# A change to a kernel

A Trainium2 kernel in raw Bass for eight cores. Each change is traced through the code before it is run; then its result is given, and at the end why.

## The inputs

The reference program's inputs, by name, type and shape, before any split over the cores:

~~~text
x: float32 [4, 512, 512]
ctx_1024: float32 [4, 512, 256]
g_xattn: float32 [2]
g_ffn: float32 [2]
L0_xattn_Wq: float32 [128, 256]
L0_xattn_bq: float32 [128]
L0_xattn_Wk: float32 [128, 256]
L0_xattn_bk: float32 [128]
L0_ffn_w_gate_up: float32 [4096, 512]
L0_ffn_w_down: float32 [512, 2048]
L1_xattn_Wq: float32 [512, 2048]
L1_xattn_Wk: float32 [256, 2048]
L1_xattn_Wv: float32 [256, 2048]
L1_xattn_Wo: float32 [2048, 512]
L1_xattn_gq: float32 [128]
L1_xattn_gk: float32 [128]
L1_ffn_gate_w: float32 [512, 8]
L1_ffn_w1: float32 [8, 512, 256]
L1_ffn_b1: float32 [8, 256]
L1_ffn_w2: float32 [8, 256, 512]
L1_ffn_b2: float32 [8, 512]
L1_ffn_shared_w1: float32 [512, 512]
L1_ffn_shared_b1: float32 [512]
L1_ffn_shared_w2: float32 [512, 512]
L1_ffn_shared_b2: float32 [512]
~~~

## The kernel

This version passes the check below. Parts that the changes do not touch are left out, as marked.

~~~python
from contextlib import ExitStack
import numpy as np
from concourse import mybir
F32 = mybir.dt.float32
F32R = mybir.dt.float32r
ALU = mybir.AluOpType
ACT = mybir.ActivationFunctionType
AX_X = mybir.AxisListType.X
CORES = 8
P = 128
B, S, D = 4, 512, 512
N = B * S // CORES
HALVES = S // N
T = N // P
SC = S // P
DC = D // P
CC = 256 // P
INTER = 2048
GCOLS = 256
IC = GCOLS // P
SWIGLU_GROUPS = INTER // GCOLS
H, HD = 16, 128
PAIRS = H // 2
QUADS = H // 4
E = 8
EXPERT_GROUPS = E + 2
EPS = 1e-5
B2_ROWS = 64 + E + 1
TILE = 1024
COL_BQ, COL_BK, COL_GQ, COL_GK, COL_B1 = 4, 5, 6, 7, 8
NCOL = COL_B1 + EXPERT_GROUPS * IC
RAW_SLOTS, RING = 3, 4
WARM_UP, KEEP_WARM = 7, (6, 5)
SWIGLU_FILL = {
    ("u", 1): [("KT", 0, 0), ("KT", 0, 1)], ("d", 0): [("KT", 0, 2), ("KT", 0, 3)],
    ("g", 2): [("K", 1, 0), ("K", 1, 1)], ("u", 2): [("K", 1, 2), ("K", 1, 3)],
    ("u", 3): [("KT", 1, 0), ("KT", 1, 1)], ("d", 2): [("KT", 1, 2), ("KT", 1, 3)],
    ("g", 4): [("K", 2, 0), ("K", 2, 1)], ("u", 4): [("K", 2, 2), ("K", 2, 3)],
    ("u", 5): [("KT", 2, 0), ("KT", 2, 1)], ("d", 4): [("KT", 2, 2), ("KT", 2, 3)],
# ... lines 40 to 42 left out
SWIGLU_ORDER = []
# ... lines 44 to 46 left out
EVAC_ORDER = []
# ... lines 48 to 57 left out
HEAD_FILL = [[("V", 0, 0)], [("V", 0, 1), ("V", 0, 2)], [("V", 0, 3)], [("K", 0, t) for t in range(4)],
             [("V", 1, t) for t in range(4)]]
GAP_FILL = [("V", 2, t) for t in range(4)] + [("V", 3, t) for t in range(4)]
KV_TASKS = [x for x in sum(HEAD_FILL, []) + SWIGLU_ORDER + GAP_FILL if x[0] in ("K", "KT", "V")]
GAP_BANKS = [2, 3, 6, 7] + [2, 3, 6, 7, 3, 6, 7, 3]
KV_BANK = [0] + [2 + n % 2 for n in range(1, len(KV_TASKS) - len(GAP_BANKS))] + GAP_BANKS
OUT_FIRST = {h: [(h - 1, t) for t in range(T)] for h in range(1, H)}
for _h, _late in ((9, []), (10, []), (11, []), (12, []), (13, [(8, 1), (9, 1)]), (14, [(10, 1)]), (15, [(11, 1)])):
    OUT_FIRST[_h] = [(_h - 1, 0)] + _late
OUT_LAST = [(12, 1), (13, 1), (15, 0), (14, 1), (15, 1)]
OUT_ORDER = [x for h in range(1, H) for x in OUT_FIRST[h]] + OUT_LAST
QUERY_LEAD = 3
FIRST_RELEASES = {h: [("Wq", h // 2 + 1)] for h in range(1, 12, 2)}
SECOND_RELEASES = {h: [("Wo", h // 2 - 1)] for h in range(3, 10, 2)}
FIRST_RELEASES[14] = [("Wo", 4), ("Wq", 7)]
SECOND_RELEASES[15] = [("Wo", 5)]
ATTENTION_TILES = [("Wq", 1)] + [x for p in range(2, PAIRS) for x in (("Wq", p), ("Wo", p - 2))] + [
    ("Wo", PAIRS - 2), ("Wo", PAIRS - 1)]
EXPERT_TILES = [("w1", 0)] + [x for g in range(1, EXPERT_GROUPS) for x in (("w1", g), ("w2", g - 1))] + [
    ("w2", EXPERT_GROUPS - 1)]
LAST_PARTS = [(t, slice(0, D)) for t in range(T - 1)] + [(T - 1, slice(n * D // 2, (n + 1) * D // 2)) for n in range(2)]
SWIGLU_TILES = [(x[0], x[1]) for x in SWIGLU_ORDER if x[0] in "gud" or (x[0] in ("K", "V") and x[2] == 3)]
TILES = [("V", 0), ("K", 0), ("V", 1)] + SWIGLU_TILES + [("V", 2), ("Wq", 0), ("V", 3)] + ATTENTION_TILES + EXPERT_TILES
TILE_AT = {tile: i for i, tile in enumerate(TILES)}
LO_ON_VECTOR = [tile[0] in ("g", "d", "w2") or tile in (("V", 0), ("K", 1), ("K", 2), ("V", 2)) for tile in TILES]
def lo_count(i):
    return LO_ON_VECTOR[:i + 1].count(LO_ON_VECTOR[i])
def wo_count(h, t):
    return OUT_ORDER.index((h, t)) + 1
def kv_at(task):
    return KV_TASKS.index(task)
def kv_done(n):
    return KV_BANK[:n + 1].count(KV_BANK[n])
def kv_count(kind, task):
    return [x[0] for x in KV_TASKS[:kv_at(task) + 1]].count(kind)
def three(nc, out, a_hi, a_lo, b_hi, b_lo, first, last):
    nc.tensor.matmul(out, a_hi, b_hi, start=first, stop=False)
    nc.tensor.matmul(out, a_hi, b_lo, start=False, stop=False)
    return nc.tensor.matmul(out, a_lo, b_hi, start=False, stop=last)
def expert_parts(g):
    return LAST_PARTS if g == EXPERT_GROUPS - 1 else [(t, slice(0, D)) for t in range(T)]
def f32(ap):
    return ap.bitcast(F32)
def build(nc, x_in, ctx_in, wa_in, wkv_in, wb_in, wc_in, wd_in, cols_in, gate_in, b2_in, out):
    ctx = ExitStack()
    with ctx:
        def sb(name, shape, dt=F32):
            return ctx.enter_context(nc.sbuf_tensor(name, shape, dt))
        def sem(name):
            return ctx.enter_context(nc.semaphore(name))
        X = sb("X", [P, T, D])
        XN = sb("XN", [P, T, D])
        P32 = XN
        RAW = sb("RAW", [P, RAW_SLOTS, TILE])
        SQ = sb("SQ", [P, 512])
        IDENT = sb("IDENT", [P, P])
        COLS = sb("COLS", [P, NCOL])
        GATE_RAW = sb("GATE_RAW", [P, DC, E])
        B2_RAW = sb("B2_RAW", [B2_ROWS, D])
        TRI = sb("TRI", [P, E, E])
        TG = sb("TG", [P, 4])
        GQK = sb("GQK", [P, 1])
        ONE = sb("ONE", [P, 2])
        WARM = sb("WARM", [P, 2])
        ST = sb("ST", [P, T, 6])
        MV = sb("MV", [P, T, 2])
        VE = sb("VE", [P, T])
        RSTD = sb("RSTD", [P, T])
        NHALF = sb("NHALF", [P, 4 * SC])
        NMAX = sb("NMAX", [P, SC])
        SUMS = sb("SUMS", [P, SC])
        RSUM = sb("RSUM", [P, SC])
        NB = sb("NB", [P, T])
        SSK = sb("SSK", [P, SC, 4])
        RK = sb("RK", [P, SC, 4])
        VQ = sb("VQ", [P, 2 * T])
        SQ_Q = sb("SQ_Q", [P, 2 * HD])
        RQ = sb("RQ", [P, 2, 2, T])
        XTh = sb("XTh", [P, DC, N], F32R)
        XTl = sb("XTl", [P, DC, N], F32R)
        W_hi = sb("W_hi", [P, RING, TILE], F32R)
        W_lo = sb("W_lo", [P, RING, TILE], F32R)
        CP = sb("CTX_OR_PROBS", [P, 2, TILE], F32R)
        QH = sb("HIDDEN_OR_QUERIES", [P, 2, 512], F32R)
        KT = sb("KT", [P, H * 2 * S], F32R)
        V012 = sb("V012", [P, 3, 2, SC, 512], F32R)
        with nc.sbuf_tensor("WORK", [P, 4096], F32) as WORK:
            pass
        V3 = sb("V3", [P, 2, SC, 512], F32R)
        PS = ctx.enter_context(nc.psum_tensor("PS", [P, 8, 512], F32))
# ... lines 148 to 150 left out
        def keys(h):
            return KT[:, 2 * S * h:2 * S * h + S], KT[:, 2 * S * h + S:2 * S * (h + 1)]
        def values(q):
            v = V012[:, q] if q < 3 else V3
            return v[:, 0], v[:, 1]
# ... lines 156 to 161 left out
        ln_stat, ln_mv, ln_ve, ln_rstd, ln_xn, ln_tr, ln_hi, ln_lo = (
            sem("ln_" + n) for n in ("stat", "mv", "ve", "rstd", "xn", "tr", "hi", "lo"))
# ... lines 164 to 174 left out
        pv_mm, o_hi, o_lo, wo_mm, c_acc = (sem("c_" + n) for n in ("pv_mm", "o_hi", "o_lo", "wo_mm", "acc"))
        gate_ld, b2_zero, gate_hi, gate_lo, b2_hi, b2_lo, tri = (
            sem("d_" + n) for n in ("gate_ld", "b2_zero", "gate_hi", "gate_lo", "b2_hi", "b2_lo", "tri"))
        lgt_mm, lgt, lg_mm, lg, gate_exp, gate_step, gates, gt_mm, gt_hi, gt_lo = (
            sem("d_" + n) for n in ("lgt_mm", "lgt", "lg_mm", "lg", "gate_exp", "gate_step", "gates", "gt_mm", "gt_hi", "gt_lo"))
        e1_mm, e32, e_hi, e_lo, e2_mm, d_acc, stored = (
            sem("d_" + n) for n in ("e1_mm", "e32", "e_hi", "e_lo", "e2_mm", "acc", "stored"))
        def tile_source(tile):
            kind, k = tile
            if kind in ("K", "V"):
                return wkv_in[k, "KV".index(kind)]
            if kind in ("g", "u", "d"):
                return wb_in[k, "gud".index(kind)]
            if kind in ("Wq", "Wo"):
                return wc_in[k, ("Wq", "Wo").index(kind)]
            return wd_in[k, ("w1", "w2").index(kind)]
        def tile_done(tile):
            kind, k = tile
            return {"K": (kv_mm, 0), "V": (kv_mm, 0), "g": (g_mm, k + 1), "u": (u_mm, k + 1), "d": (d_mm, T * (k + 1)),
                    "Wq": (q_mm, 2 * k + 2), "Wo": (wo_mm, max(wo_count(2 * k + j, t) for j in range(2) for t in range(T)) if kind == "Wo" else 0), "w1": (e1_mm, IC * (k + 1)),
                    "w2": (e2_mm, T * (k + 1))}[kind] if kind not in ("K", "V") else (kv_mm, kv_at((kind, k, 3)) + 1)
        def raw_of(i):
            slot = (i + 2) % RAW_SLOTS
            return slot, (i + 2) // RAW_SLOTS + (slot > 0)
        def parts(tile):
            slot = TILE_AT[tile] % RING
            return W_hi[:, slot, :], W_lo[:, slot, :]
        def wait_tile(pe, tile):
            i = TILE_AT[tile]
            pe.wait_ge(w_lo[LO_ON_VECTOR[i]], lo_count(i))
        def tile_hi(act, i):
            slot, loads = raw_of(i)
            act.wait_ge(raw_ld[slot], 16 * loads)
            if i >= RING:
                act.wait_ge(*tile_done(TILES[i - RING]))
            nc.scalar.activation(W_hi[:, i % RING, :], RAW[:, slot, :], ACT.Copy).then_inc(w_hi, 1)
        def tile_lo(eng, ops, i):
            eng.wait_ge(w_hi, i + 1)
            ops.tensor_tensor(W_lo[:, i % RING, :], RAW[:, raw_of(i)[0], :], f32(W_hi[:, i % RING, :]),
                              ALU.subtract).then_inc(w_lo[LO_ON_VECTOR[i]], 1)
        def lo_after(eng, ops, tile):
            i = TILE_AT[tile] + RING
            if i < len(TILES) and LO_ON_VECTOR[i] == (ops is nc.vector):
                tile_lo(eng, ops, i)
        def tile_after(act, tile):
            i = TILE_AT[tile] + RING
            if i < len(TILES):
                tile_hi(act, i)
        LN_BANKS = [[0, 1], [4, 5], [4, 5], [4, 5]]
        def ln_stats(dve, k, t):
            nc.vector.bn_stats(ST[:, t, :], X[:, t, :]).then_inc(ln_stat, 1)
            dve.wait_ge(ln_stat, T * k + t + 1)
            nc.vector.bn_aggr(MV[:, t, :], ST[:, t, :]).then_inc(ln_mv, 1)
        def ln_rsqrt(pool, k):
            for t in range(T):
                pool.wait_ge(ln_mv, T * k + t + 1)
                nc.gpsimd.tensor_scalar(VE[:, t:t + 1], MV[:, t, 1:2], EPS, None, ALU.add).then_inc(ln_ve, 1)
                pool.wait_ge(ln_ve, T * k + t + 1)
                nc.gpsimd.tensor_tensor(RSTD[:, t:t + 1], VE[:, t:t + 1], NHALF[:, 0:1], ALU.pow).then_inc(ln_rstd, 1)
        def ln_scale(dve, k, t):
            dve.wait_ge(ln_rstd, T * k + t + 1)
            nc.vector.tensor_scalar(XN[:, t, :], X[:, t, :], MV[:, t, 0:1], RSTD[:, t:t + 1], ALU.subtract,
                                    ALU.mult).then_inc(ln_xn, 1)
        def ln_transpose(pe, k, t):
            pe.wait_ge(ln_xn, T * k + t + 1)
            for c in range(DC):
                last = nc.tensor.transpose(PS[:, LN_BANKS[k][t], c * P:(c + 1) * P], XN[:, t, c * P:(c + 1) * P], IDENT[:, :])
            last.then_inc(ln_tr, 1)
        def ln_tile(k, t):
            rows = slice(t * P, (t + 1) * P)
            return PS[:, LN_BANKS[k][t], :].rearrange("p (c n) -> p c n", c=DC), XTh[:, :, rows], XTl[:, :, rows]
        def ln_hi_part(act, k, t):
            bank, hi, _ = ln_tile(k, t)
            act.wait_ge(ln_tr, T * k + t + 1)
            nc.scalar.activation(hi, bank, ACT.Copy).then_inc(ln_hi, 1)
        def ln_lo_part(dve, k, t):
            bank, hi, lo = ln_tile(k, t)
            dve.wait_ge(ln_hi, T * k + t + 1)
            nc.vector.tensor_tensor(lo, bank, f32(hi), ALU.subtract).then_inc(ln_lo, 1)
        def kv_tensor(pe, task):
            kind, q, t = task
            n = kv_at(task)
            bank = KV_BANK[n]
            if n in (1, 2):
                pe.wait_ge(a_qk_lo, 2)
            if kv_done(n) > 1:
                pe.wait_ge(kv_free[bank], kv_done(n) - 1)
            if kind == "KT":
                for c in range(SC):
                    pe.wait_ge(k_norm, SC * q + c + 1)
                    last = nc.tensor.transpose(PS[:, bank, c * P:(c + 1) * P], K32[:, c, t * HD:(t + 1) * HD], IDENT[:, :])
            else:
                wait_tile(pe, (kind, q))
                wh, wl = parts((kind, q))
                for c in range(CC):
                    rows = slice(t * P, (t + 1) * P)
                    last = three(nc, PS[:, bank, :], CTh[:, c, rows], CTl[:, c, rows], wh[:, c * 512:(c + 1) * 512],
                                 wl[:, c * 512:(c + 1) * 512], c == 0, c == CC - 1)
            last.then_inc(kv_mm, 1)
        def kv_scalar(act, task):
            kind, q, t = task
            n = kv_at(task)
            act.wait_ge(kv_mm, n + 1)
            bank = PS[:, KV_BANK[n], :]
            if kind == "K":
                nc.scalar.activation(K32[:, t, :], bank, ACT.Copy).then_inc(kv_free[KV_BANK[n]], 1)
            elif kind == "KT":
                nc.scalar.activation(keys(4 * q + t)[0], bank, ACT.Copy, scale=GQK[:, 0:1]).then_inc(kt_hi, 1)
            else:
                nc.scalar.activation(values(q)[0][:, t, :], bank, ACT.Copy).then_inc(v_hi, 1)
        def k_square(act, q, t):
            at = kv_at(("K", q, t))
            act.wait_ge(kv_free[KV_BANK[at]], kv_done(at))
            if q or t:
                act.wait_ge(k_sum, SC * q + t)
            nc.scalar.activation(SQ[:, :], K32[:, t, :], ACT.Square).then_inc(k_pow, 1)
        def kv_vector(dve, task):
            kind, q, t = task
            n = kv_at(task)
            bank = PS[:, KV_BANK[n], :]
            if kind == "K":
                dve.wait_ge(k_pow, SC * q + t + 1)
                if q:
                    dve.wait_ge(k_rms, SC * (q - 1) + t + 1)
                nc.vector.tensor_reduce(SSK[:, t, :], SQ.rearrange("p (h d) -> p h d", h=4), AX_X, ALU.add).then_inc(k_sum, 1)
            elif kind == "KT":
                kh, kl = keys(4 * q + t)
                dve.wait_ge(kt_hi, kv_count("KT", task))
                nc.vector.scalar_tensor_tensor(kl, bank, GQK[:, 0:1], f32(kh), ALU.mult, ALU.subtract).then_inc(
                    kv_free[KV_BANK[n]], 1)
            else:
                vh, vl = values(q)
                dve.wait_ge(v_hi, kv_count("V", task))
                nc.vector.tensor_tensor(vl[:, t, :], bank, f32(vh[:, t, :]), ALU.subtract).then_inc(kv_free[KV_BANK[n]], 1)
        def k_scale(pool, q, t):
            n = SC * q + t + 1
            pool.wait_ge(k_sum, n)
            nc.gpsimd.tensor_scalar(SSK[:, t, :], SSK[:, t, :], HD * EPS, None, ALU.add).then_inc(k_eps, 1)
            pool.wait_ge(k_eps, n)
            nc.gpsimd.tensor_tensor(RK[:, t, :], SSK[:, t, :], NHALF[:, 0:4], ALU.pow).then_inc(k_rms, 1)
            pool.wait_ge(k_rms, n)
            k = K32[:, t, :].rearrange("p (h d) -> p h d", h=4)
            nc.gpsimd.tensor_tensor(k, k, RK[:, t, :].unsqueeze(2).to_broadcast([P, 4, HD]), ALU.mult).then_inc(k_norm, 1)
# ... lines 318 to 324 left out
        SIL = WORK[:, 0:512]
        Hh, Hl = (QH[:, k, :].rearrange("p (i n) -> p i n", i=IC) for k in range(2))
        Qh, Ql = (QH[:, k, :].rearrange("p (h n) -> p h n", h=2) for k in range(2))
        def head_parts(h):
            at = 2 * S * h
            return KT[:, at:at + N], KT[:, at + N:at + 2 * N]
        EH = [[KT[:, 2048 * s + 512 * k:2048 * s + 512 * (k + 1)].rearrange("p (i n) -> p i n", i=IC) for k in range(2)]
# ... lines 332 to 336 left out
        def expert_bank(g, n):
            return E2_BANK[g % 2] + n if n < T else E2_BANK[1 - g % 2]
        BIAS = [COLS[:, COL_BQ:COL_BQ + 1], COLS[:, COL_BK:COL_BK + 1]]
        A_QK_BANK = [2, 3]
        GATE_BANK, UP_BANK = [6, 4], [7, 5]
        Q_BANK, O_BANK, S_BANK, T_BANK = 2, 3, 4, 6
        LG_BANK, GT_BANK, E1_BANK, E2_BANK = 0, 1, [2, 3], [4, 6]
        Q32 = SQ
        LOG = SQ[:, 0:16].rearrange("p (t e) -> p t e", t=T)
        RANK = SQ[:, 16:32].rearrange("p (t e) -> p t e", t=T)
        GATES = SQ[:, 192:384].rearrange("p (t k e) -> p t k e", t=T, k=3)
        GS = SQ[:, 50:66].rearrange("p (t e) -> p t e", t=T)
        LGT = XN[0:E, 1, 0:N]
        LMAX, GSUM = SQ[:, 66:68], SQ[:, 68:70]
        CMP, CEQ = (SQ[:, 192 + 128 * k:320 + 128 * k].rearrange("p (t e j) -> p t e j", t=T, e=E) for k in range(2))
        with nc.Block() as block:
            @block.sync
            def _(sp):
                sp.dma_start(RAW[:, 1, 0:512], wa_in).then_inc(raw_ld[1], 16)
# ... lines 356 to 372 left out
                for n, (t, part) in enumerate(LAST_PARTS):
                    sp.wait_ge(d_acc, T * (EXPERT_GROUPS - 1) + n + 1)
                    sp.dma_start(out[t * P:(t + 1) * P, part], X[:, t, part]).then_inc(stored, 16)
                sp.wait_ge(stored, 16 * len(LAST_PARTS))
            @block.gpsimd
# ... lines 378 to 390 left out
                def tile_after(tile):
                    lo_after(pool, nc.gpsimd, tile)
                def query_rms(p):
                    pool.wait_ge(q_sq, T * (p + 1))
                    nc.gpsimd.tensor_scalar(VQ[:, :], VQ[:, :], HD * EPS, None, ALU.add).then_inc(vq, 1)
                    pool.wait_ge(vq, p + 1)
                    if p >= 2:
                        pool.wait_ge(c_exp, T * 2 * (p - 1))
                    nc.gpsimd.tensor_tensor(RQ[:, p % 2].rearrange("p h t -> p (h t)"), VQ[:, :], NHALF[:, 0:2 * T],
                                            ALU.pow).then_inc(rq, 1)
# ... lines 401 to 432 left out
            def _(act):
# ... lines 434 to 474 left out
                def hidden_hi(g):
                    act.wait_ge(h32, g + 1)
                    if g:
                        act.wait_ge(d_mm, T * g)
                    nc.scalar.activation(QH[:, 0, :], PS[:, UP_BANK[g % 2], :], ACT.Copy).then_inc(h_hi, 1)
# ... lines 480 to 498 left out
                def copy_queries(p, t):
                    act.wait_ge(q_mm, T * p + t + 1)
                    if p:
                        act.wait_ge(qt_mm, p)
                    pair = slice(t * 2 * HD, (t + 1) * 2 * HD)
                    nc.scalar.activation(Q32[:, pair], PS[:, Q_BANK, pair], ACT.Copy).then_inc(q_cp, 1)
                def square_queries(p, t):
                    act.wait_ge(q_cp, T * p + t + 1)
                    if p or t:
                        act.wait_ge(q_sq, T * p + t)
                    pair = slice(t * 2 * HD, (t + 1) * 2 * HD)
                    nc.scalar.activation(SQ_Q[:, :], Q32[:, pair], ACT.Square).then_inc(q_pow, 1)
                def split_queries(p):
                    act.wait_ge(qt_mm, p + 1)
                    if p:
                        act.wait_ge(s_mm, T * 2 * p)
                    nc.scalar.activation(QH[:, 0, :], PS[:, Q_BANK, :], ACT.Copy).then_inc(q_hi, 1)
                def exps(h, t):
                    act.wait_ge(c_nb, T * h + t + 1)
                    nc.scalar.activation(PS[:, S_BANK + t, :], PS[:, S_BANK + t, :], ACT.Exp, bias=NB[:, t:t + 1],
                                         scale=RQ[:, h // 2 % 2, h % 2, t:t + 1],
                                         accum_out=SUMS[:, t:t + 1]).then_inc(c_exp, 1)
                def head_hi(h):
                    act.wait_ge(pv_mm, h + 1)
                    nc.scalar.activation(head_parts(h)[0], PS[:, O_BANK, 0:N], ACT.Copy).then_inc(o_hi, 1)
                for task in GAP_FILL[:3]:
                    kv_scalar(act, task)
                for t in range(T):
                    ln_hi_part(act, 2, t)
                kv_scalar(act, GAP_FILL[3])
                tile_after(act, ("V", 2))
# ... lines 530 to 544 left out
                for h in range(H):
                    if h:
                        head_hi(h - 1)
                    for j in range(2):
                        act.wait_ge(c_t_mm, 2 * h + j + 1)
                        if h and j == 0:
                            act.wait_ge(pv_mm, h)
                        nc.scalar.activation(CP[:, 0, 512 * j:512 * (j + 1)], PS[:, T_BANK + j, :], ACT.Copy).then_inc(c_t_hi, 1)
                    for tile in FIRST_RELEASES.get(h, []):
                        tile_after(act, tile)
# ... lines 555 to 570 left out
                        split_queries(h // 2 + 1)
                    if h == 8:
                        act.wait_ge(gate_ld, 64)
                        act.wait_ge(s_mm, T * 7)
                        nc.scalar.activation(GWh, GATE_RAW[:, :, :], ACT.Copy).then_inc(gate_hi, 1)
                        nc.scalar.activation(B2, B2_RAW[:, :], ACT.Copy).then_inc(b2_hi, 1)
                head_hi(H - 1)
                act.wait_ge(warm, 2)
                nc.scalar.activation(WARM[:, 0:1], ONE[:, 0:1], ACT.Gelu).then_inc(warm, 1)
                tile_after(act, ("Wo", PAIRS - 2))
                def expert_hi(g):
                    act.wait_ge(e32, IC * (g + 1))
                    if g >= 2:
                        act.wait_ge(e2_mm, T * (g - 1))
                    nc.scalar.activation(EH[g % 2][0].rearrange("p i n -> p (i n)"), E32[g % 2], ACT.Copy).then_inc(e_hi, 1)
                for t in range(T):
                    ln_hi_part(act, 3, t)
                tile_after(act, ("Wo", PAIRS - 1))
                act.wait_ge(lgt_mm, 1)
                nc.scalar.activation(LGT, PS[0:E, GT_BANK, 0:N], ACT.Copy).then_inc(lgt, 1)
                for g in range(EXPERT_GROUPS):
                    if g >= 2:
                        act.wait_ge(e_lo, g - 1)
                    for i in range(IC):
                        act.wait_ge(e1_mm, IC * g + i + 1)
                        if i == 0:
                            act.wait_ge(e1_mm, IC * g + IC)
                        b1 = COL_B1 + IC * g + i
                        nc.scalar.activation(E32[g % 2][:, i * N:(i + 1) * N], PS[:, E1_BANK[g % 2], i * N:(i + 1) * N], ACT.Gelu,
                                             bias=COLS[:, b1:b1 + 1]).then_inc(e32, 1)
                    expert_hi(g)
                    tile_after(act, ("w1", g))
                    if g == 1:
                        act.wait_ge(lg, 1)
                        nc.scalar.activation(LOG, LOG, ACT.Exp).then_inc(gate_exp, 1)
                    if g == 3:
                        act.wait_ge(gt_mm, 1)
                        nc.scalar.activation(GT, PS[0:B2_ROWS, GT_BANK, 0:N], ACT.Copy).then_inc(gt_hi, 1)
                    if g:
                        tile_after(act, ("w2", g - 1))
            @block.vector
            def _(dve):
# ... lines 613 to 615 left out
                nc.vector.tensor_tensor(WAl.rearrange("p c n -> p (c n)"), RAW[:, 1, 0:512],
                                        f32(WAh.rearrange("p c n -> p (c n)")), ALU.subtract).then_inc(wa_lo, 1)
                for c in range(CC):
                    dve.wait_ge(ctx_hi, c + 1)
                    nc.vector.tensor_tensor(CTl[:, c, :], RAW[:, 0, c * S:(c + 1) * S], f32(CTh[:, c, :]),
                                            ALU.subtract).then_inc(ctx_lo, 1)
                dve.wait_ge(x_ld, 16)
                for t in range(T):
# ... lines 624 to 626 left out
                nc.vector.tensor_scalar(GQK[:, :], COLS[:, COL_GQ:COL_GQ + 1], COLS[:, COL_GK:COL_GK + 1], float(np.sqrt(HD)),
                                        ALU.mult, ALU.mult).then_inc(gqk_done, 1)
                for j in range(2):
                    dve.wait_ge(a_qk_hi, j + 1)
# ... lines 631 to 654 left out
                def residual(t, done, value, gate, acc):
                    dve.wait_ge(done, value)
                    nc.vector.scalar_tensor_tensor(X[:, t, :], PS[:, t, :], TG[:, gate:gate + 1], X[:, t, :], ALU.mult,
                                                   ALU.add).then_inc(acc, 1)
# ... lines 659 to 675 left out
                def hidden_lo(g):
                    dve.wait_ge(h_hi, g + 1)
                    nc.vector.tensor_tensor(QH[:, 1, :], PS[:, UP_BANK[g % 2], :], f32(QH[:, 0, :]), ALU.subtract).then_inc(h_lo, 1)
# ... lines 679 to 710 left out
                def query_sums(p, t):
                    n = T * p + t
                    dve.wait_ge(q_pow, n + 1)
                    if p and t == 0:
                        dve.wait_ge(rq, p)
                    nc.vector.tensor_reduce(VQ.rearrange("p (j t) -> p t j", j=2)[:, t, :],
                                            SQ_Q.rearrange("p (j d) -> p j d", j=2), AX_X, ALU.add).then_inc(q_sq, 1)
                def queries_lo(p):
                    dve.wait_ge(q_hi, p + 1)
                    nc.vector.tensor_tensor(QH[:, 1, :], PS[:, Q_BANK, :], f32(QH[:, 0, :]), ALU.subtract).then_inc(q_lo, 1)
                def maximum(h, t):
                    n = T * h + t + 1
                    dve.wait_ge(s_mm, n)
                    nc.vector.tensor_reduce(NMAX[:, t:t + 1], PS[:, S_BANK + t, :], AX_X, ALU.max, negate=True).then_inc(c_max, 1)
                    dve.wait_ge(c_max, n)
                    if t == 0:
                        dve.wait_ge(rq, h // 2 + 1)
                    if h:
                        dve.wait_ge(c_exp, n - T)
                    nc.vector.tensor_scalar(NB[:, t:t + 1], NMAX[:, t:t + 1], RQ[:, h // 2 % 2, h % 2, t:t + 1], None,
                                            ALU.mult).then_inc(c_nb, 1)
                def normalise(h):
                    for t in range(T):
                        n = T * h + t + 1
                        dve.wait_ge(c_exp, n)
                        nc.vector.reciprocal(RSUM[:, t:t + 1], SUMS[:, t:t + 1]).then_inc(c_rsum, 1)
                        dve.wait_ge(c_rsum, n)
                        if h and t == 0:
                            dve.wait_ge(c_t_mm, 2 * h)
                        nc.vector.tensor_scalar(P32[:, t, :], PS[:, S_BANK + t, :], RSUM[:, t:t + 1], None, ALU.mult).then_inc(c_nrm, 1)
                def probs_lo(h, j):
                    half = slice(512 * j, 512 * (j + 1))
                    dve.wait_ge(c_t_hi, 2 * h + j + 1)
                    nc.vector.tensor_tensor(CP[:, 1, half], PS[:, T_BANK + j, :], f32(CP[:, 0, half]),
                                            ALU.subtract).then_inc(c_t_lo, 1)
                def head_lo(h):
                    dve.wait_ge(o_hi, h + 1)
                    hi, lo = head_parts(h)
                    nc.vector.tensor_tensor(lo, PS[:, O_BANK, 0:N], f32(hi), ALU.subtract).then_inc(o_lo, 1)
                query_sums(0, 0)
                kv_vector(dve, GAP_FILL[4])
                query_sums(0, 1)
                queries_lo(0)
                kv_vector(dve, GAP_FILL[5])
                kv_vector(dve, GAP_FILL[6])
# ... lines 756 to 760 left out
                for h in range(H):
# ... lines 762 to 773 left out
                        queries_lo(h // 2 + 1)
                    if h == 8:
                        dve.wait_ge(gate_hi, 1)
                        nc.vector.tensor_tensor(GWl, GATE_RAW[:, :, :], f32(GWh), ALU.subtract).then_inc(gate_lo, 1)
                        dve.wait_ge(b2_hi, 1)
                        nc.vector.tensor_tensor(B2[B2_LO], B2_RAW[B2_LO, :], f32(B2[B2_LO]), ALU.subtract).then_inc(b2_lo, 1)
                head_lo(H - 1)
                for t in range(T):
                    residual(t, wo_mm, wo_count(H - 1, t), 2, c_acc)
                    if t:
                        ln_scale(dve, 3, t - 1)
                    dve.wait_ge(c_acc, t + 1)
                    ln_stats(dve, 3, t)
                ln_scale(dve, 3, T - 1)
                for t in range(T):
                    ln_lo_part(dve, 3, t)
                lo_after(dve, nc.vector, ("Wo", PAIRS - 2))
                steps = [0]
                def step(ins):
                    steps[0] += 1
                    ins.then_inc(gate_step, 1)
                    dve.wait_ge(gate_step, steps[0])
                def rank_logits():
                    dve.wait_ge(lg_mm, 1)
                    dve.wait_ge(tri, 2)
                    step(nc.vector.tensor_copy(LOG.rearrange("p t e -> p (t e)"), PS[:, LG_BANK, 0:T * E]))
# ... lines 800 to 807 left out
                    nc.vector.tensor_scalar(RANK, RANK, 1.5, None, ALU.is_lt)
                    nc.vector.tensor_tensor(LOG, LOG, LMAX.unsqueeze(2).to_broadcast([P, T, E]), ALU.subtract).then_inc(lg, 1)
                def gate_weights():
                    dve.wait_ge(gate_exp, 1)
                    step(nc.vector.tensor_tensor(RANK, LOG, RANK, ALU.mult))
                    step(nc.vector.memset(GATES, 0.0))
                    step(nc.vector.tensor_reduce(GSUM, RANK, AX_X, ALU.add))
                    step(nc.vector.reciprocal(LMAX, GSUM))
                    nc.vector.memset(GATES[:, :, :, E:E + 1], 1.0)
                    thrice = [P, T, 3, E]
                    step(nc.vector.tensor_tensor(GATES[:, :, :, 0:E], RANK.unsqueeze(2).to_broadcast(thrice),
                                                 LMAX.unsqueeze(2).unsqueeze(3).to_broadcast(thrice), ALU.mult))
                    step(nc.vector.tensor_scalar(GS, GATES[:, :, 0, 0:E], TG[:, 3:4], None, ALU.mult))
                    nc.vector.tensor_copy(GSUM, LMAX).then_inc(gates, 1)
                def expert_lo(g):
                    dve.wait_ge(e_hi, g + 1)
                    nc.vector.tensor_tensor(EH[g % 2][1].rearrange("p i n -> p (i n)"), E32[g % 2],
                                            f32(EH[g % 2][0].rearrange("p i n -> p (i n)")), ALU.subtract).then_inc(e_lo, 1)
                def add_expert(g):
                    for n, (t, part) in enumerate(expert_parts(g)):
                        dve.wait_ge(e2_mm, T * g + n + 1)
                        if g:
                            dve.wait_ge(d_acc, T * (g - 1) + t + 1)
                        gate = TG[:, 3:4] if g in (0, EXPERT_GROUPS - 1) else GS[:, t, g - 1:g]
                        nc.vector.scalar_tensor_tensor(X[:, t, part], PS[:, expert_bank(g, n), part], gate, X[:, t, part],
                                                       ALU.mult, ALU.add).then_inc(d_acc, 1)
# ... lines 834 to 848 left out
            def _(pe):
                def keep_warm(products, bank):
                    for _ in range(products):
                        nc.tensor.matmul(PS[:, bank, 0:P], IDENT[:, :], IDENT[:, :], start=True, stop=True)
# ... lines 853 to 937 left out
                def queries_t(p):
                    pe.wait_ge(q_cp, T * (p + 1))
                    for j in range(2):
                        for t in range(T):
                            last = nc.tensor.transpose(PS[:, Q_BANK, j * N + t * P:j * N + (t + 1) * P],
                                                       Q32[:, (2 * t + j) * HD:(2 * t + j + 1) * HD], IDENT[:, :])
                    last.then_inc(qt_mm, 1)
                def scores(h):
                    kh, kl = keys(h)
                    pe.wait_ge(q_lo, h // 2 + 1)
                    for t in range(T):
                        if h:
                            pe.wait_ge(c_nrm, T * (h - 1) + t + 1)
                        rows = slice(t * P, (t + 1) * P)
                        three(nc, PS[:, S_BANK + t, :], Qh[:, h % 2, rows], Ql[:, h % 2, rows], kh, kl, True, True).then_inc(s_mm, 1)
                def probs_t(h):
                    for j in range(2):
                        if h:
                            pe.wait_ge(c_t_lo, 2 * (h - 1) + j + 1)
                        for c in range(2):
                            for t in range(T):
                                if j == 0:
                                    pe.wait_ge(c_nrm, T * h + t + 1)
                                last = nc.tensor.transpose(PS[:, T_BANK + j, c * N + t * P:c * N + (t + 1) * P],
                                                           P32[:, t, (2 * j + c) * P:(2 * j + c + 1) * P], IDENT[:, :])
                        last.then_inc(c_t_mm, 1)
                def heads_out(h):
                    vh, vl = values(h // 4)
                    d = slice(h % 4 * HD, (h % 4 + 1) * HD)
                    if h:
                        pe.wait_ge(o_lo, h)
                    else:
                        pe.wait_ge(kv_free[O_BANK], KV_BANK.count(O_BANK))
                    for c in range(SC):
                        pe.wait_ge(c_t_lo, 2 * h + c // 2 + 1)
                        last = three(nc, PS[:, O_BANK, 0:N], vh[:, c, d], vl[:, c, d], PTh[:, c, :], PTl[:, c, :], c == 0,
                                     c == SC - 1)
                    last.then_inc(pv_mm, 1)
                def out_product(h, t):
                    wait_tile(pe, ("Wo", h // 2))
                    wh, wl = parts(("Wo", h // 2))
                    w = slice(h % 2 * D, (h % 2 + 1) * D)
                    pe.wait_ge(o_lo, h + 1)
                    rows = slice(t * P, (t + 1) * P)
                    hi, lo = head_parts(h)
                    three(nc, PS[:, t, :], hi[:, rows], lo[:, rows], wh[:, w], wl[:, w], h == 0, h == H - 1).then_inc(wo_mm, 1)
                for task in GAP_FILL[:3]:
                    kv_tensor(pe, task)
                for t in range(T):
                    ln_transpose(pe, 2, t)
                kv_tensor(pe, GAP_FILL[3])
                pe.wait_ge(kv_free[Q_BANK], KV_BANK.count(Q_BANK))
                for t in range(T):
                    pe.wait_ge(ln_lo, T * 2 + t + 1)
                    queries(0, t)
                    kv_tensor(pe, GAP_FILL[4 + t])
# ... lines 994 to 996 left out
                kv_tensor(pe, GAP_FILL[7])
                queries(1, 0)
                for bank in (T_BANK, T_BANK + 1):
                    pe.wait_ge(kv_free[bank], KV_BANK.count(bank))
                pe.wait_ge(b_acc, T)
                for h in range(H):
                    probs_t(h)
                    if h + 1 < H:
                        scores(h + 1)
                    if h + QUERY_LEAD < H:
                        queries((h + QUERY_LEAD) // 2, (h + 1) % 2)
                    for product in OUT_FIRST.get(h, []):
                        out_product(*product)
# ... lines 1010 to 1012 left out
                for product in OUT_LAST:
                    out_product(*product)
                def expert_in(g):
                    wait_tile(pe, ("w1", g))
                    if g >= 2:
                        pe.wait_ge(e32, IC * (g - 1))
                    wh, wl = parts(("w1", g))
                    for i in range(IC):
                        for c in range(DC):
                            w = slice(c * GCOLS + i * P, c * GCOLS + (i + 1) * P)
                            last = three(nc, PS[:, E1_BANK[g % 2], i * N:(i + 1) * N], wh[:, w], wl[:, w], XTh[:, c, :],
                                         XTl[:, c, :], c == 0, c == DC - 1)
                        last.then_inc(e1_mm, 1)
                def expert_out(g):
                    last_g = g == EXPERT_GROUPS - 1
                    wait_tile(pe, ("w2", g))
                    pe.wait_ge(e_lo, g + 1)
                    wh, wl = parts(("w2", g))
                    hh, hl = EH[g % 2]
                    for n, (t, part) in enumerate(expert_parts(g)):
                        rows = slice(t * P, (t + 1) * P)
                        if n >= T:
                            pe.wait_ge(d_acc, T * g)
                        elif g >= 2:
                            pe.wait_ge(d_acc, T * (g - 2) + t + 1)
                        for i in range(IC):
                            w = slice(i * D + part.start, i * D + part.stop)
                            last = three(nc, PS[:, expert_bank(g, n), part], hh[:, i, rows], hl[:, i, rows], wh[:, w], wl[:, w],
                                         i == 0, i == IC - 1 and not last_g)
                        if last_g:
                            last = nc.tensor.matmul(PS[:, expert_bank(g, n), part], GT[:, rows], B2[:, part], start=False, stop=True)
                        last.then_inc(e2_mm, 1)
                for t in range(T):
                    keep_warm(KEEP_WARM[t], Q_BANK)
                    ln_transpose(pe, 3, t)
                pe.wait_ge(gate_lo, 1)
                pe.wait_ge(c_acc, T)
                for t in range(T):
                    rows = slice(t * P, (t + 1) * P)
                    pe.wait_ge(ln_lo, T * 3 + t + 1)
                    for c in range(DC):
                        last = three(nc, PS[0:E, GT_BANK, rows], GWh[:, c, :], GWl[:, c, :], XTh[:, c, rows], XTl[:, c, rows],
                                     c == 0, c == DC - 1)
                last.then_inc(lgt_mm, 1)
                expert_in(0)
                pe.wait_ge(lgt, 1)
                for t in range(T):
                    last = nc.tensor.transpose(PS[:, LG_BANK, t * E:(t + 1) * E], LGT[:, t * P:(t + 1) * P], IDENT[0:E, 0:E])
                last.then_inc(lg_mm, 1)
                for g in range(1, EXPERT_GROUPS):
                    expert_in(g)
                    if g == 3:
                        pe.wait_ge(gates, 1)
                        for t in range(T):
                            last = nc.tensor.transpose(PS[0:B2_ROWS, GT_BANK, t * P:(t + 1) * P],
                                                       GATES[:, t].rearrange("p k e -> p (k e)")[:, 0:B2_ROWS], IDENT[:, :])
                        last.then_inc(gt_mm, 1)
                    expert_out(g - 1)
# ... lines 1071 to 1075 left out
    def chunks(w, n):
        return w.reshape(n, P, -1).transpose(1, 0, 2).reshape(P, -1)
# ... lines 1078 to 1088 left out
    w1, w2, b1 = ([shared[0], *experts, shared[1]] for experts, shared in (
        (a["L1_ffn_w1"], [a["L1_ffn_shared_w1"][:, s] for s in halves]),
        (a["L1_ffn_w2"], [a["L1_ffn_shared_w2"][s] for s in halves]),
        (a["L1_ffn_b1"], [a["L1_ffn_shared_b1"][s] for s in halves])))
# ... lines 1093 to 1102 left out
def kernel(**inputs):
    import concourse.bacc as bacc
    from concourse.bass_utils import run_bass_kernel_spmd
    nc = bacc.Bacc("TRN2", target_bir_lowering=False, num_devices=CORES)
    cores = layout(inputs)
    args = [nc.dram_tensor(k, v.shape, mybir.dt.from_np(v.dtype), kind="ExternalInput").ap() for k, v in cores[0].items()]
    out = nc.dram_tensor("out", (N, D), F32, kind="ExternalOutput").ap()
    build(nc, *args, out)
    results = run_bass_kernel_spmd(nc, cores, core_ids=list(range(CORES))).results
    return np.concatenate([r["out"] for r in results]).reshape(B, S, D)
~~~

## The check

Each version is built for the chip and then run in the instruction-level simulator with its race detector on. The run must end, and the outputs must be finite and agree with the reference within bounds. A version can fail by a data race, a semaphore race, a deadlock, NaN or inf, wrong values, a read of memory that it has not written, or a refusal by the build. The simulator fills memory that was never written with NaN and refuses most reads of bytes that still belong to an earlier tile.

## Change 1, to the kernel above

~~~diff
--- before.py
+++ after.py
@@ -30,7 +30,7 @@
 COL_BQ, COL_BK, COL_GQ, COL_GK, COL_B1 = 4, 5, 6, 7, 8
 NCOL = COL_B1 + EXPERT_GROUPS * IC
 RAW_SLOTS, RING = 3, 4
-WARM_UP, KEEP_WARM = 7, (6, 5)
+WARM_UP, KEEP_WARM = 7, (7, 1)
 SWIGLU_FILL = {
     ("u", 1): [("KT", 0, 0), ("KT", 0, 1)], ("d", 0): [("KT", 0, 2), ("KT", 0, 3)],
     ("g", 2): [("K", 1, 0), ("K", 1, 1)], ("u", 2): [("K", 1, 2), ("K", 1, 3)],
@@ -64,8 +64,8 @@
 OUT_FIRST = {h: [(h - 1, t) for t in range(T)] for h in range(1, H)}
 for _h, _late in ((9, []), (10, []), (11, []), (12, []), (13, [(8, 1), (9, 1)]), (14, [(10, 1)]), (15, [(11, 1)])):
     OUT_FIRST[_h] = [(_h - 1, 0)] + _late
-OUT_LAST = [(12, 1), (13, 1), (15, 0), (14, 1), (15, 1)]
-OUT_ORDER = [x for h in range(1, H) for x in OUT_FIRST[h]] + OUT_LAST
+OUT_EARLY, OUT_LAST = [(13, 1)], [(12, 1), (15, 0), (14, 1), (15, 1)]
+OUT_ORDER = [x for h in range(1, H - 1) for x in OUT_FIRST[h]] + OUT_EARLY + OUT_FIRST[H - 1] + OUT_LAST
 QUERY_LEAD = 3
 FIRST_RELEASES = {h: [("Wq", h // 2 + 1)] for h in range(1, 12, 2)}
 SECOND_RELEASES = {h: [("Wo", h // 2 - 1)] for h in range(3, 10, 2)}
@@ -221,6 +221,7 @@
             if i < len(TILES):
                 tile_hi(act, i)
         LN_BANKS = [[0, 1], [4, 5], [4, 5], [4, 5]]
+        HALF_BANKS = [5, 6]
         def ln_stats(dve, k, t):
             nc.vector.bn_stats(ST[:, t, :], X[:, t, :]).then_inc(ln_stat, 1)
             dve.wait_ge(ln_stat, T * k + t + 1)
@@ -250,6 +251,28 @@
         def ln_lo_part(dve, k, t):
             bank, hi, lo = ln_tile(k, t)
             dve.wait_ge(ln_hi, T * k + t + 1)
+            nc.vector.tensor_tensor(lo, bank, f32(hi), ALU.subtract).then_inc(ln_lo, 1)
+        def ln_scale_half(dve, n):
+            part = slice(n * 2 * P, (n + 1) * 2 * P)
+            dve.wait_ge(ln_rstd, T * 4)
+            nc.vector.tensor_scalar(XN[:, 1, part], X[:, 1, part], MV[:, 1, 0:1], RSTD[:, 1:2], ALU.subtract,
+                                    ALU.mult).then_inc(ln_xn, 1)
+        def ln_transpose_half(pe, n):
+            pe.wait_ge(ln_xn, T * 3 + 2 + n)
+            for c in (2 * n, 2 * n + 1):
+                last = nc.tensor.transpose(PS[:, HALF_BANKS[n], c * P:(c + 1) * P], XN[:, 1, c * P:(c + 1) * P], IDENT[:, :])
+            last.then_inc(ln_tr, 1)
+        def ln_half(n):
+            cs, rows = slice(2 * n, 2 * n + 2), slice(P, 2 * P)
+            bank = PS[:, HALF_BANKS[n], :].rearrange("p (c n) -> p c n", c=DC)
+            return bank[:, cs], XTh[:, cs, rows], XTl[:, cs, rows]
+        def ln_hi_half(act, n):
+            bank, hi, _ = ln_half(n)
+            act.wait_ge(ln_tr, T * 3 + 2 + n)
+            nc.scalar.activation(hi, bank, ACT.Copy).then_inc(ln_hi, 1)
+        def ln_lo_half(dve, n):
+            bank, hi, lo = ln_half(n)
+            dve.wait_ge(ln_hi, T * 3 + 2 + n)
             nc.vector.tensor_tensor(lo, bank, f32(hi), ALU.subtract).then_inc(ln_lo, 1)
         def kv_tensor(pe, task):
             kind, q, t = task
@@ -518,9 +541,9 @@
                     nc.scalar.activation(PS[:, S_BANK + t, :], PS[:, S_BANK + t, :], ACT.Exp, bias=NB[:, t:t + 1],
                                          scale=RQ[:, h // 2 % 2, h % 2, t:t + 1],
                                          accum_out=SUMS[:, t:t + 1]).then_inc(c_exp, 1)
-                def head_hi(h):
+                def head_hi(h, rows=slice(0, N)):
                     act.wait_ge(pv_mm, h + 1)
-                    nc.scalar.activation(head_parts(h)[0], PS[:, O_BANK, 0:N], ACT.Copy).then_inc(o_hi, 1)
+                    nc.scalar.activation(head_parts(h)[0][:, rows], PS[:, O_BANK, rows], ACT.Copy).then_inc(o_hi, 1)
                 for task in GAP_FILL[:3]:
                     kv_scalar(act, task)
                 for t in range(T):
@@ -574,7 +597,8 @@
                         act.wait_ge(s_mm, T * 7)
                         nc.scalar.activation(GWh, GATE_RAW[:, :, :], ACT.Copy).then_inc(gate_hi, 1)
                         nc.scalar.activation(B2, B2_RAW[:, :], ACT.Copy).then_inc(b2_hi, 1)
-                head_hi(H - 1)
+                for t in range(T):
+                    head_hi(H - 1, slice(t * P, (t + 1) * P))
                 act.wait_ge(warm, 2)
                 nc.scalar.activation(WARM[:, 0:1], ONE[:, 0:1], ACT.Gelu).then_inc(warm, 1)
                 tile_after(act, ("Wo", PAIRS - 2))
@@ -583,11 +607,10 @@
                     if g >= 2:
                         act.wait_ge(e2_mm, T * (g - 1))
                     nc.scalar.activation(EH[g % 2][0].rearrange("p i n -> p (i n)"), E32[g % 2], ACT.Copy).then_inc(e_hi, 1)
-                for t in range(T):
-                    ln_hi_part(act, 3, t)
+                ln_hi_part(act, 3, 0)
+                for n in range(2):
+                    ln_hi_half(act, n)
                 tile_after(act, ("Wo", PAIRS - 1))
-                act.wait_ge(lgt_mm, 1)
-                nc.scalar.activation(LGT, PS[0:E, GT_BANK, 0:N], ACT.Copy).then_inc(lgt, 1)
                 for g in range(EXPERT_GROUPS):
                     if g >= 2:
                         act.wait_ge(e_lo, g - 1)
@@ -599,6 +622,9 @@
                         nc.scalar.activation(E32[g % 2][:, i * N:(i + 1) * N], PS[:, E1_BANK[g % 2], i * N:(i + 1) * N], ACT.Gelu,
                                              bias=COLS[:, b1:b1 + 1]).then_inc(e32, 1)
                     expert_hi(g)
+                    if g == 0:
+                        act.wait_ge(lgt_mm, 1)
+                        nc.scalar.activation(LGT, PS[0:E, GT_BANK, 0:N], ACT.Copy).then_inc(lgt, 1)
                     tile_after(act, ("w1", g))
                     if g == 1:
                         act.wait_ge(lg, 1)
@@ -743,10 +769,10 @@
                     dve.wait_ge(c_t_hi, 2 * h + j + 1)
                     nc.vector.tensor_tensor(CP[:, 1, half], PS[:, T_BANK + j, :], f32(CP[:, 0, half]),
                                             ALU.subtract).then_inc(c_t_lo, 1)
-                def head_lo(h):
-                    dve.wait_ge(o_hi, h + 1)
+                def head_lo(h, rows=slice(0, N), part=0):
+                    dve.wait_ge(o_hi, h + 1 + part)
                     hi, lo = head_parts(h)
-                    nc.vector.tensor_tensor(lo, PS[:, O_BANK, 0:N], f32(hi), ALU.subtract).then_inc(o_lo, 1)
+                    nc.vector.tensor_tensor(lo[:, rows], PS[:, O_BANK, rows], f32(hi[:, rows]), ALU.subtract).then_inc(o_lo, 1)
                 query_sums(0, 0)
                 kv_vector(dve, GAP_FILL[4])
                 query_sums(0, 1)
@@ -777,16 +803,18 @@
                         nc.vector.tensor_tensor(GWl, GATE_RAW[:, :, :], f32(GWh), ALU.subtract).then_inc(gate_lo, 1)
                         dve.wait_ge(b2_hi, 1)
                         nc.vector.tensor_tensor(B2[B2_LO], B2_RAW[B2_LO, :], f32(B2[B2_LO]), ALU.subtract).then_inc(b2_lo, 1)
-                head_lo(H - 1)
+                for t in range(T):
+                    head_lo(H - 1, slice(t * P, (t + 1) * P), t)
                 for t in range(T):
                     residual(t, wo_mm, wo_count(H - 1, t), 2, c_acc)
-                    if t:
-                        ln_scale(dve, 3, t - 1)
                     dve.wait_ge(c_acc, t + 1)
                     ln_stats(dve, 3, t)
-                ln_scale(dve, 3, T - 1)
-                for t in range(T):
-                    ln_lo_part(dve, 3, t)
+                ln_scale(dve, 3, 0)
+                for n in range(2):
+                    ln_scale_half(dve, n)
+                ln_lo_part(dve, 3, 0)
+                for n in range(2):
+                    ln_lo_half(dve, n)
                 lo_after(dve, nc.vector, ("Wo", PAIRS - 2))
                 steps = [0]
                 def step(ins):
@@ -977,7 +1005,7 @@
                     wait_tile(pe, ("Wo", h // 2))
                     wh, wl = parts(("Wo", h // 2))
                     w = slice(h % 2 * D, (h % 2 + 1) * D)
-                    pe.wait_ge(o_lo, h + 1)
+                    pe.wait_ge(o_lo, h + 1 + (t if h == H - 1 else 0))
                     rows = slice(t * P, (t + 1) * P)
                     hi, lo = head_parts(h)
                     three(nc, PS[:, t, :], hi[:, rows], lo[:, rows], wh[:, w], wl[:, w], h == 0, h == H - 1).then_inc(wo_mm, 1)
@@ -1000,6 +1028,9 @@
                     pe.wait_ge(kv_free[bank], KV_BANK.count(bank))
                 pe.wait_ge(b_acc, T)
                 for h in range(H):
+                    if h == H - 1:
+                        for product in OUT_EARLY:
+                            out_product(*product)
                     probs_t(h)
                     if h + 1 < H:
                         scores(h + 1)
@@ -1023,6 +1054,23 @@
                             last = three(nc, PS[:, E1_BANK[g % 2], i * N:(i + 1) * N], wh[:, w], wl[:, w], XTh[:, c, :],
                                          XTl[:, c, :], c == 0, c == DC - 1)
                         last.then_inc(e1_mm, 1)
+                def first_expert_in():
+                    wait_tile(pe, ("w1", 0))
+                    wh, wl = parts(("w1", 0))
+                    for i in range(IC):
+                        region = PS[:, E1_BANK[0], i * N:(i + 1) * N]
+                        for c in range(DC):
+                            w = slice(c * GCOLS + i * P, c * GCOLS + (i + 1) * P)
+                            if i == 0:
+                                pe.wait_ge(ln_hi, T * 3 + 2 + c // 2)
+                            nc.tensor.matmul(region, wh[:, w], XTh[:, c, :], start=c == 0, stop=False)
+                            nc.tensor.matmul(region, wl[:, w], XTh[:, c, :], start=False, stop=False)
+                        for c in range(DC):
+                            w = slice(c * GCOLS + i * P, c * GCOLS + (i + 1) * P)
+                            if i == 0:
+                                pe.wait_ge(ln_lo, T * 3 + 2 + c // 2)
+                            last = nc.tensor.matmul(region, wh[:, w], XTl[:, c, :], start=False, stop=c == DC - 1)
+                        last.then_inc(e1_mm, 1)
                 def expert_out(g):
                     last_g = g == EXPERT_GROUPS - 1
                     wait_tile(pe, ("w2", g))
@@ -1042,25 +1090,28 @@
                         if last_g:
                             last = nc.tensor.matmul(PS[:, expert_bank(g, n), part], GT[:, rows], B2[:, part], start=False, stop=True)
                         last.then_inc(e2_mm, 1)
-                for t in range(T):
-                    keep_warm(KEEP_WARM[t], Q_BANK)
-                    ln_transpose(pe, 3, t)
+                keep_warm(KEEP_WARM[0], Q_BANK)
+                ln_transpose(pe, 3, 0)
+                keep_warm(KEEP_WARM[1], Q_BANK)
+                for n in range(2):
+                    ln_transpose_half(pe, n)
+                first_expert_in()
                 pe.wait_ge(gate_lo, 1)
                 pe.wait_ge(c_acc, T)
                 for t in range(T):
                     rows = slice(t * P, (t + 1) * P)
-                    pe.wait_ge(ln_lo, T * 3 + t + 1)
                     for c in range(DC):
                         last = three(nc, PS[0:E, GT_BANK, rows], GWh[:, c, :], GWl[:, c, :], XTh[:, c, rows], XTl[:, c, rows],
                                      c == 0, c == DC - 1)
                 last.then_inc(lgt_mm, 1)
-                expert_in(0)
-                pe.wait_ge(lgt, 1)
-                for t in range(T):
-                    last = nc.tensor.transpose(PS[:, LG_BANK, t * E:(t + 1) * E], LGT[:, t * P:(t + 1) * P], IDENT[0:E, 0:E])
-                last.then_inc(lg_mm, 1)
                 for g in range(1, EXPERT_GROUPS):
                     expert_in(g)
+                    if g == 1:
+                        pe.wait_ge(lgt, 1)
+                        for t in range(T):
+                            last = nc.tensor.transpose(PS[:, LG_BANK, t * E:(t + 1) * E], LGT[:, t * P:(t + 1) * P],
+                                                       IDENT[0:E, 0:E])
+                        last.then_inc(lg_mm, 1)
                     if g == 3:
                         pe.wait_ge(gates, 1)
                         for t in range(T):
~~~

### Trace

1. The diff, hunk by hunk.
 - `KEEP_WARM` becomes (7, 1): dummy matmuls into bank 2.
 - `OUT_EARLY = [(13, 1)]` moves one output product; `OUT_ORDER` and the `wo_mm` counts shift.
 - `HALF_BANKS = [5, 6]` is added, with half versions of scale, transpose, hi and lo for row tile 1 (`ln_xn`, `ln_tr`, `ln_hi`, `ln_lo`; XN, XTh, XTl).
 - `head_hi` takes `rows`; head 15 is copied in two halves from bank 3, with two `o_hi` increments.
 - The ACT tail uses the half versions, and the LGT copy moves behind `expert_hi(0)`.
 - `head_lo` takes `rows` and `part`; head 15 gives two `o_lo` increments.
 - The DVE tail puts scales and lo parts after both residuals.
 - `out_product` waits `o_lo` 16 or 17 for head 15.
 - PE issues `OUT_EARLY` before `probs_t(15)`.
 - `first_expert_in` is new in bank 2; logits follow it; the LGT transposes move behind `expert_in(1)`.

2. Output order. There are 32 products. `OUT_LAST` now holds positions 29 to 32: (12,1)=29, (15,0)=30, (14,1)=31, (15,1)=32. (11,1) moves from 27 to 28. PE issues (13,1), `probs_t(15)`, (14,0), (11,1), which matches the list. Could a slot be released too soon? For Wo 6, `tile_done` takes the maximum over heads 12 and 13, which is 29, the place of (12,1). Wo 5 gets 28 and Wo 7 gets 32. Residuals wait for 30 and 32. In bank 1, `h == 0` still comes first and (15,1) last. Counts and issue order agree.

3. Can (13,1) stall before `probs_t(15)`? It waits `o_lo >= 14` and tile Wo 6. `OUT_FIRST[14]` contains (13,0), which made the same two waits one trip earlier. No new dependency arises.

4. LN counters. After k = 0..2 each stands at 6. Tile 0 brings 7, the halves 8 and 9. `ln_transpose_half` waits `ln_xn` 8+n, `ln_hi_half` waits `ln_tr` 8+n, and `ln_lo_half` waits `ln_hi` 8+n. `ln_scale_half` waits `ln_rstd` 8. DVE finishes all three scales before it waits on `ln_hi`, so PE and ACT can advance; there is no cycle. DVE also issues all its residuals first, and both statistics exist by then.

5. Half banks. Half 0 writes bank 5 columns 0:256, half 1 bank 6 columns 256:512. `bank[:, cs]` reads chunks 0,1 and 2,3 of the respective banks. Could old readers of bank 6 (probabilities) remain? `heads_out(15)` requires all `c_t_lo`, whose DVE instructions read it last. Bank 5 was last read by `normalise(15)`, earlier in the DVE queue than the scales behind `ln_xn`. PE writing bank 6 while ACT reads bank 5 touches different banks. Later, `expert_out(1)` writes bank 6; PE has by then passed `ln_hi` 9 and `ln_lo` 9.

6. `first_expert_in`. For i=0, c=0 and 1 wait `ln_hi` 8, and c=2 and 3 wait 9; tile 0 is included at 7. The third product waits `ln_lo` 8 and 9. The products are wh·XTh, wl·XTh, wh·XTl: the same sum as `three`. The start flag is at c=0 and the stop at the last XTl product. i=1's start clears bits across bank 2, but i=0's group is complete then, and its data stays. `keep_warm` precedes it on PE.

7. Logits. The removed `ln_lo` waits are covered by the wait to 9 above; `c_acc >= T` stays before bank 1 is rewritten. ACT reaches `lgt_mm` after `expert_hi(0)`, which needs only `e1_mm` 2, issued before. PE waits `lgt` only after `expert_in(1)`, whose tile w1 1 was released by Wo 5. `expert_in(1)` writes bank 3 after `o_lo` 17. `lg_mm` does not need `e_lo`. No circular wait shows. The LGT write to XN half 0 follows PE's transposes of it through `lgt_mm`.

8. Does anything overwrite LGT before its later transposes? GELU of group 1 may now run beside them, writing `E32[1]`. The definition of `E32` is left out, so no fault is claimed from it. The DVE expert-loop order and the layout are also left out.

9. The split of head 15. ACT issues `head_hi(15, 0:128)`, which brings `o_hi` to 16, then at once `head_hi(15, 128:256)`; the second call's only wait, `pv_mm` 16, is already met. DVE's first half waits `o_hi >= h + 1 + part` = 16 and reads `PS[:, O_BANK, rows]` with rows 0:128. The two instructions that may now run together are ACT reading bank 3 columns 128:256 and DVE reading bank 3 columns 0:128. Both cover all 128 partitions.

10. Does a line order that pair? ACT's second copy waits on nothing from DVE: `o_lo` is waited only by PE. DVE's first half does not wait for 17. Before the change there was one copy, and `head_lo` waited for it, so ACT had left bank 3 before DVE entered. The Trainium skill's PSUM page says that two engines on one bank and quadrant at once collide, reads against reads and disjoint columns included, and that readers mostly get wrong data. The columns being disjoint therefore does not close it.

11. SBUF around the split: ACT writes hi columns 128:256 while DVE reads hi 0:128 and PE's (15,0) reads rows 0:128 after `o_lo` 16. (15,1) waits for 17. These are disjoint and ordered; only the bank is shared.

12. Ranking. Counts, slots, LN halves and the first expert close. The one open place is bank 3 in head 15: ACT's second half against DVE's first half, released by the same increment, and hence likely to overlap on every run. Both are reads, so a detector that looks only for a write in the pair would let it by; that is the main doubt. By the bank rule, the forecast is a PSUM bank conflict reported as a data race.

Verdict before the run: it fails with a data race (chance of passing: 45 in 100).

### Result

The version failed with a data race.

~~~text
PsumBankConflict: PSUM bank conflict (core 0): DVE READ(PS) and the earlier Activation READ(PS) both use PSUM bank 3, partitions 0-31, and nothing orders them: the earlier instruction is Activation instruction #274 and engine DVE is only synchronized with Activation instructions through #273.
Prior Instruction I-1134 : ACT Activation wait:S[c_pv_mm]>=16 out=[dt.float32r@KT_set+15488:[[16384, 128], [1, 128]]] in=[dt.float32@PS_set+1664:[[4096, 128], [1, 128]], 0, 1, 0] func=ActivationFunctionType.Copy  update:S[c_o_hi]++1
Current Instruction I-2052 : DVE TensorTensor wait:S[c_o_hi]>=16 out=[dt.float32r@KT_set+15616:[[16384, 128], [1, 128]]] in=[dt.float32@PS_set+1536:[[4096, 128], [1, 128]], dt.float32@KT_set+15360:[[16384, 128], [1, 128]]] op=AluOpType.subtract  update:S[c_o_lo]++1
~~~

## Trying a fix

Steps 9 and 10 found it. I-1134 is ACT's second copy, bank 3 from offset 1664; I-2052 is DVE's first subtract from 1536, released at `c_o_hi` 16. Both DVE halves need 17, since the second copy is #274 and 16 orders DVE only through #273.

~~~diff
--- before.py
+++ after.py
@@ -805,5 +805,5 @@
                         nc.vector.tensor_tensor(B2[B2_LO], B2_RAW[B2_LO, :], f32(B2[B2_LO]), ALU.subtract).then_inc(b2_lo, 1)
                 for t in range(T):
-                    head_lo(H - 1, slice(t * P, (t + 1) * P), t)
+                    head_lo(H - 1, slice(t * P, (t + 1) * P), T - 1)
                 for t in range(T):
                     residual(t, wo_mm, wo_count(H - 1, t), 2, c_acc)
~~~

With `part` equal to `T - 1` both DVE halves wait for `o_hi` 17, so ACT has left bank 3. Neither ACT copy waits on DVE, so no cycle arises, and `o_lo` still reaches 16 and 17. The half banks 5 and 6 stay separate. The main remaining risk is the later reading of LGT beside the GELU of group 1, if the left-out `E32[1]` overlaps it. Chance of passing: 69 in 100.

The patched version failed with a data race.

~~~text
RaceCondition: Single-core race (core 0)
WRITE(XN) without proper synchronization with prior op READ(XN) which is PE instruction #1656, but this WRITE is only synchronized with PE instructions through #1655.
Prior Instruction I-4427 :  PE Matmult wait:S[d_lgt]>=1 out=[dt.float32@PS_set:[[4096, 128], [1, 8]]] in=[dt.float32@IDENT_set:[[128, 8], [1, 8]], dt.float32@XN_set+512:[[1024, 8], [1, 128]]] start_tensor_calc=True stop_tensor_calc=True is_transpose=True tile_size=(32, 128) tile_position=(0, 0) 
Current Instruction I-1163 : ACT Activation wait:S[d_e1_mm]>=4 out=[dt.float32@XN_set+512:[[1024, 128], [1, 256]]] in=[dt.float32@PS_set+1536:[[4096, 128], [1, 256]], dt.float32@COLS_set+10:[[28, 128], [1, 1]], 1, 0] func=ActivationFunctionType.Gelu  update:S[d_e32]++1
~~~

### A second try, on top of the first

The bank 3 fault is gone; a second one that it hid now shows. I-4427 is PE #1656, the last of the two LGT transposes, reading XN from offset 512 on 8 partitions. I-1163 is ACT's first GELU of group 1, writing offsets 512 to 767, so `E32[1]` covers LGT. It waits `e1_mm` 4, which `expert_in(1)` gives. The change moved both transposes behind `expert_in(1)`, so that count no longer covers them. The repair must hold that GELU until `lg_mm` 1, attached to the second transpose. A wait on ACT keeps the new PE order; moving the transposes back would undo it. Groups 3 and later follow on ACT, and the LGT copy already waits for `lgt_mm`, so no other place needs it.

~~~diff
--- before.py
+++ after.py
@@ -615,4 +615,6 @@
                     if g >= 2:
                         act.wait_ge(e_lo, g - 1)
+                    if g == 1:
+                        act.wait_ge(lg_mm, 1)
                     for i in range(IC):
                         act.wait_ge(e1_mm, IC * g + i + 1)
~~~

ACT writes `E32[1]` only after the second transpose. PE needs `lgt` 1 for it, which ACT gives in group 0, and tile w1 1, released by Wo 5; neither waits for the held GELU, so no cycle forms. DVE already waits for `lg_mm`, and a second waiter takes nothing from the count. The left-out DVE loop order could still hide another fault. Chance of passing: 86 in 100.

The patched version passed the check.

The pass confirms that both waits together satisfy the check; the patched version was not run on a chip. Both cure: DVE gives up its overlap with ACT's second copy, GELU of group 1 its start before the transposes end. The output split and new PE order stay. In try 2, "the last of the two LGT transposes" is false: offset 512 and output column 0 are the first's; the second reads from 640.

## Why change 1 failed

The rule that decides the first fault is on the PSUM page of the Trainium skill: two engines on one bank and quadrant conflict, two reads and disjoint columns included. Before the change one copy gave one increment, so ACT had left bank 3 before DVE entered.

The second fault is a write after a read in SBUF: a count does not cover what its engine issues after the instruction that gives it. Before the change PE issued the LGT transposes ahead of `expert_in(1)`, so the GELU's wait on the latter's count covered them as well.

On a chip, overlapping reads raise PSUM_COLLISION, and colliding readers mostly get wrong data, by the same page. How far the two overlap in time is not run.

The trace in hindsight. Steps 9 and 10 decided the first fault. Step 8 named the second as a doubt, and the run after the first try bore it out: `E32[1]` lies over LGT.

Recounted: 32 products; (11,1) at 28, (12,1) at 29, (15,0) at 30, (14,1) at 31, (15,1) at 32; LN counts 7, 8 and 9. One phrase of step 12 is false: "released by the same increment" fits only DVE's first half, since ACT's second copy waits for `pv_mm` 16 alone, as step 9 says. Its "The one open place is bank 3" is false too, for the LGT transposes were open as well.

Step 12's doubt, that a detector might let two reads by, is settled: it reports READ against READ.

To carry over. When one engine's access to a PSUM bank is split in pieces with an increment each, check that another engine released by an earlier piece does not enter that bank in the same 32-partition quadrant while a later piece runs there, even if both only read and the columns are disjoint. When a read is moved behind the instruction that gives a count, check every writer that relied on that count to cover it.
